# A change to a kernel

A Trainium2 kernel in raw Bass. Each change is traced through the code before it is run; then its result is given, and at the end why.

## The inputs

From the reference program:

~~~python
kernel_name = 'mk_adj_preln_d4_adj_128_f2ca2a'
~~~

The reference program's inputs, by name, type and shape:

~~~text
x: float32 [64, 256, 128]
adj: float32 [64, 256, 256]
L0_gnn_W: float32 [128, 128]
L0_gnn_b: float32 [128]
L1_gnn_att_w: float32 [256]
L1_gnn_att_b: float32 []
L2_gnn_W1: float32 [256, 128]
L2_gnn_b1: float32 [128]
L2_gnn_g1: float32 [128]
L2_gnn_be1: float32 [128]
L2_gnn_W2: float32 [256, 128]
L2_gnn_b2: float32 [128]
L2_gnn_g2: float32 [128]
L2_gnn_be2: float32 [128]
L3_gnn_ws0: float32 [128, 128]
L3_gnn_bs0: float32 [128]
L3_gnn_wd0: float32 [128, 128]
L3_gnn_bd0: float32 [128]
L3_gnn_wn0: float32 [128, 128]
L3_gnn_bn0: float32 [128]
L3_gnn_wu0: float32 [384, 128]
L3_gnn_bu0: float32 [128]
L3_gnn_ws1: float32 [128, 128]
L3_gnn_bs1: float32 [128]
L3_gnn_wd1: float32 [128, 128]
L3_gnn_bd1: float32 [128]
L3_gnn_wn1: float32 [128, 128]
L3_gnn_bn1: float32 [128]
L3_gnn_wu1: float32 [384, 128]
L3_gnn_bu1: float32 [128]
L3_gnn_ws2: float32 [256, 128]
L3_gnn_bs2: float32 [128]
L3_gnn_wd2: float32 [256, 128]
L3_gnn_bd2: float32 [128]
L3_gnn_wn2: float32 [256, 128]
L3_gnn_bn2: float32 [128]
L3_gnn_wu2: float32 [384, 128]
L3_gnn_bu2: float32 [128]
L3_gnn_ws3: float32 [384, 128]
L3_gnn_bs3: float32 [128]
L3_gnn_wd3: float32 [384, 128]
L3_gnn_bd3: float32 [128]
L3_gnn_wn3: float32 [384, 128]
L3_gnn_bn3: float32 [128]
L3_gnn_wu3: float32 [384, 128]
L3_gnn_bu3: float32 [128]
~~~

## The kernel

This version passes the check below. Parts that the changes do not touch are left out, as marked.

~~~python
from contextlib import ExitStack
import concourse.bass as bass
from concourse import mybir
P = 128
ALU = mybir.AluOpType
ACT = mybir.ActivationFunctionType
AX = mybir.AxisListType
F32 = mybir.dt.float32
BF16 = mybir.dt.bfloat16
I32 = mybir.dt.int32
U32 = mybir.dt.uint32
B, N, D = 64, 256, 128
NB = N // P
GB = 4
GROUPS = B // GB
LN_EPS = 1e-5
# ... lines 17 to 21 left out
    def sb(self, name, shape, dtype=F32):
        return self.stack.enter_context(self.nc.sbuf_tensor(self.prefix + name, shape, dtype))
# ... lines 24 to 40 left out
        loaded, consts, turned, copied, folded, kept, widened, biased, stored = (
            s.sem(n) for n in ("loaded", "consts", "turned", "copied", "folded", "kept", "widened", "biased", "stored"))
# ... lines 43 to 77 left out
        ident, neg_half = keep["ident"], keep["neg_half"]
# ... lines 79 to 153 left out
EXP_TABLES = "exp_and_others"
GELU_TABLES = "gelu_and_others"
RANKS = 21
SLOTS = N + 8
CHUNKS = -(-SLOTS // P)
UNITS = GB * NB
HALF = UNITS // 2
BY_ACT = 6
LOWEST = -3.4028235e38
RING = 4
# ... lines 164 to 166 left out
class Plan:
    def __init__(self, nc, start):
        self.nc, self.at, self.number = nc, start, 0
    def take(self, size):
        first = self.at
        self.at += -(-size // 32) * 32
        return first
    def view(self, name, shape, first, dtype=F32):
        return self.nc.alloc_sbuf_tensor_at("v_" + name, shape, dtype, offset=first)
    def sb(self, name, shape, dtype=F32):
        size = 2 if dtype == BF16 else 4
        for n in shape[1:]:
            size *= n
        return self.view(name, shape, self.take(size), dtype)
def network(nc, w, keep, out):
    with ExitStack() as stack:
        s = Scope(nc, stack, "n_")
        ident, neg_half, bc = keep["ident"], keep["neg_half"], keep["broadcast"]
        plan = Plan(nc, keep["free_from"])
# ... lines 186 to 191 left out
# ... lines 192 to 198 stand in the diff
        W1c, b1c = keep["W1"], bc["L2_gnn_b1"]
        ident16 = plan.sb("ident16", [P, P], BF16)
# ... lines 201 to 209 left out
        at = plan.take(UNITS * D * 4)
# ... lines 211 to 214 left out
        at = plan.take(UNITS * D * 4)
# ... lines 216 to 218 left out
        at = plan.take(GB * 2 * NB * N * 4)
# ... lines 220 to 222 left out
        at = plan.take(GB * NB * N * 4)
        total = plan.view("total", [P, GB, NB * N], at)
        onehot = plan.view("onehot", [P, 2, NB, UNITS * P], at, BF16)
        upd = plan.view("upd", [P, UNITS, D], at)
        unormed = plan.view("unormed", [P, UNITS, D], at + UNITS * D * 4)
# ... lines 228 to 235 stand in the diff
        rowT, colA = adjT3, adj_l3
        fT = plan.sb("fT", [P, GB, 3, N])
        at = plan.take(GB * NB * 2 * D * 4)
# ... lines 239 to 243 left out
        stats = plan.sb("stats", [P, UNITS, 6])
        mv = plan.sb("mv", [P, UNITS, 2])
# ... lines 246 to 259 left out
        n_slots = plan.sb("n_slots", [1, GROUPS], I32)
# ... lines 261 to 264 left out
        nstats = plan.sb("nstats", [P, UNITS, 6])
# ... lines 266 to 272 stand in the diff
        clamped = plan.sb("clamped", [P, GB, 2, NB])
# ... lines 274 to 278 left out
        names = ("consts", "w1_ready",
# ... lines 280 to 283 left out
                 "lns_ready", "cols_ready", "cols_turned", "rows_kept", "gate_made", "pair_made", "square_ready",
# ... lines 285 to 291 stand in the diff
                 "diag_ready", "diag2_ready", "summed", "z_made", "z_ready", "msg_ready", "agg_done", "agg_kept",
                 "upd_made", "upd_read", "upd_var_ready", "upd_rstd_ready", "upd_scaled", "upd_shifted", "x2_ready",
                 "mv3_ready", "var3_ready", "rstd3_ready", "h3_ready", "h3_turned", "h3_kept", "adj3_turned",
                 "adjT3_kept", "row_squared", "col_squared", "summed3", "clamped3", "inv_ready", "norms_spread",
                 "scaled3", "sd_made", "sd_kept", "f_made", "f_kept", "f_turned", "x_ready")
        sem = {n: s.sem(n) for n in names}
# ... lines 298 to 303 left out
        bank_b = s.psum("bank_b", [P, 2, 512])
        bank_c = s.psum("bank_c", [P, 2, 512])
        bank_d = s.psum("bank_d", [P, 2, 512])
# ... lines 307 to 312 stand in the diff
        ps_norms = [bank_d[:, i].rearrange("p (k n) -> p k n", k=NB) for i in range(2)]
# ... lines 314 to 332 left out
                sp.sem_inc(keep["held"], 1)
# ... lines 334 to 341 left out
                    sp.wait_ge(sem["index_ready"], g + 2)
                    sp.sem_inc(keep["held"], 1)
# ... lines 344 to 346 left out
                    sp.sem_inc(keep["held"], 1)
                    sp.wait_ge(sem["signed"], (g + 3) * (2 * UNITS))
                    sp.sem_inc(keep["held"], 1)
                    sp.wait_ge(sem["adj_turned"], (g + 3) * GB)
                    sp.sem_inc(keep["held"], 1)
# ... lines 352 to 355 left out
                        sp.sem_inc(keep["held"], 1)
# ... lines 357 to 360 left out
                        sp.sem_inc(keep["held"], 1)
# ... lines 362 to 384 left out
        def _(pool):
            nc.gpsimd.memset(half[:], 0.5)
# ... lines 387 to 393 stand in the diff
                nc.gpsimd.memset(cols[:, :, q, c:c + 3], -0.5 if q == 1 else 1.0)
            nc.gpsimd.affine_select(out=ident16[:], in_=ident16[:], compare_op=ALU.not_equal, fill=1.0, base=0,
                                    pattern=[[-1, P]], channel_multiplier=1)
            pool.drain().then_inc(sem["consts"], 1)
            minus_half = neg_half[:, 0:UNITS]
            count = pool.alloc_register("before_pool")
            pool.sem_inc(sem["diag2_ready"], 1)
            pool.sem_inc(sem["prstd_ready"], 1)
            pool.sem_inc(sem["z_ready"], 2)
            pool.reg_mov(count, 0)
            def layer0_powers(z_):
                pool.wait_ge(sem["var0_ready"], z_ + 1)
                nc.gpsimd.tensor_tensor(rstd[:], var[:], minus_half, ALU.pow).then_inc(sem["rstd0_ready"], 1)
# ... lines 407 to 411 left out
            def split_m(a):
                done = pool.snap(a * GB)
                pool.wait_ge(sem["nvar_ready"], a + 1)
                nc.gpsimd.tensor_tensor(nrstd[:], nvar[:], minus_half, ALU.pow).then_inc(sem["nrstd_ready"], 1)
                for b in range(GB):
                    units = of(b)
# ... lines 418 to 421 left out
            def slots(g):
                pool.wait_ge(sem["slots_ready"], g + 1)
                n = pool.value_load(n_slots[0:1, bass.ds(g, 1)], min_val=7, max_val=N)
                pairs = pool.snap((n + 1) // 2)
                before = pool.snap(count)
                def shift(par, steps, half_):
                    units = slice(half_ * HALF, (half_ + 1) * HALF)
                    pool.wait_ge(sem["z_made"], steps * 2 + (half_ + 1))
                    nc.gpsimd.tensor_tensor(z[par][:, units], z[par][:, units], wide(bc["L2_gnn_be1"])[:, units],
                                            ALU.add).then_inc(sem["z_ready"], 1)
                def diagonals(par, steps, slot):
                    pool.wait_ge(sem["summed"], steps * 2 + 2)
                    for u in range(BY_ACT, UNITS):
                        ins = nc.gpsimd.tensor_tensor(diag[par][:, u], ident[:],
# ... lines 436 to 449 stand in the diff
                with pool.Fori(1, pairs) as i:
# ... lines 451 to 454 left out
                after = pool.snap(count)
# ... lines 456 to 458 left out
            def mix(g, l1=True, l0=True, l3=True, u=True):
                a, z_, t = g + 1, g + 2, g - 1
                if l1:
                    done = pool.snap(a * GB)
                    pool.wait_ge(sem["pc_ready"], a + 1)
                    nc.gpsimd.tensor_tensor(small["pn"][:], small["pc"][:], half[:], ALU.pow).then_inc(sem["pn_ready"], 1)
                    nc.gpsimd.tensor_tensor(small["rpn"][:], small["pc"][:], minus_half, ALU.pow).then_inc(sem["rpn_ready"], 1)
                if l0:
                    pool.wait_ge(sem["var0_ready"], z_ + 1)
                    nc.gpsimd.tensor_tensor(rstd[:], var[:], minus_half, ALU.pow).then_inc(sem["rstd0_ready"], 1)
                if u:
                    pool.wait_ge(sem["upd_var_ready"], g + 1)
                    nc.gpsimd.tensor_tensor(nrstd[:], nvar[:], minus_half, ALU.pow).then_inc(sem["upd_rstd_ready"], 1)
                if l3:
                    for i in range(2):
                        pool.wait_ge(sem["clamped3"], t * 2 + (i + 1))
                        nc.gpsimd.tensor_tensor(inv[:, 2 * i:2 * i + 2], clamped[:, 2 * i:2 * i + 2], neg_half[:, 0:4 * NB].rearrange(
                            "p (b a k) -> p b a k", b=2, a=2), ALU.pow).then_inc(sem["inv_ready"], 1)
# ... lines 477 to 482 stand in the diff
                if l1:
# ... lines 484 to 487 left out
                    for b in range(GB):
                        pool.wait_ge(sem["ln_ready"], done + (b + 1))
                        nc.gpsimd.tensor_tensor(total[:, b], pair[:, b, 0], pair[:, b, 1], ALU.add).then_inc(sem["total_ready"], 1)
                if u:
                    pool.wait_ge(sem["mv3_ready"], g + 1)
                    pool.sem_inc(keep["held"], 1)
                    nc.gpsimd.tensor_scalar(var3[:], mv3[:, :, 1], LN_EPS, 1.0, ALU.add, ALU.mult).then_inc(sem["var3_ready"], 1)
# ... lines 495 to 515 left out
            mix(GROUPS, l1=False, l0=False, u=False)
# ... lines 517 to 525 stand in the diff
                where = bass.ds(z_ * UNITS + u, 1)
# ... lines 527 to 555 left out
            def squares(t, b):
# ... lines 557 to 566 left out
                nc.scalar.activation(adjT3[:, b], ps_l3[b % 2], ACT.Copy).then_inc(sem["adjT3_kept"], 1)
            def keep_sd(t, l, b):
                act.wait_ge(sem["sd_made"], t * (4 * GB) + (l * GB + b + 1))
                if l == 0:
                    act.wait_ge(x_stored[b], t * 16)
                nc.scalar.activation(sd[:, b], ps_l3[b % 2], ACT.Copy).then_inc(sem["sd_kept"], 1)
            def keep_f(t, l, b):
                act.wait_ge(sem["f_made"], t * (4 * GB) + (l * GB + b + 1))
                nc.scalar.activation(fT[:, b, L3_SLOT[l + 1]], ps_f[b % 2], ACT.Tanh,
                                     bias=keep["l3_c"][:, l:l + 1]).then_inc(sem["f_kept"], 1)
            def seed(par, half_):
                units = slice(half_ * HALF, (half_ + 1) * HALF)
                nc.scalar.activation(ps_m[par][:, units], own[:, units], ACT.Copy).then_inc(sem["seeded"], 1)
# ... lines 580 to 590 stand in the diff
                nc.scalar.activation(hT2[:], ps_m[0].rearrange("p (b k) d -> p b (k d)", b=GB), ACT.Relu)\
                    .then_inc(sem["h2_kept"], 1)
                act.wait_ge(sem["onehot_ready"], first_ahead + 1)
                keep_spread(g, first_ahead + 1)
            def split_m(a):
                done = act.snap(a * GB)
                def keep_hi(b):
                    act.wait_ge(sem["m_made"], done + (b + 1))
                    nc.scalar.activation(parts[:, of(b), 0], node_terms(b)[:, :, 0], ACT.Copy).then_inc(sem["hi_ready"], 1)
                def keep_mid(b):
                    act.wait_ge(sem["rest_ready"], done + (b + 1))
                    nc.scalar.activation(parts[:, of(b), 1], m[:, of(b)], ACT.Copy).then_inc(sem["mid_ready"], 1)
# ... lines 603 to 612 left out
                for par in range(2):
# ... lines 614 to 622 stand in the diff
                    act.wait_ge(sem["z_ready"], steps * 2 + (half_ + 1))
                    act.wait_ge(sem["summed"], steps * 2 + (half_ + 1))
                    nc.scalar.activation(msg[par][:, units], z[par][:, units], ACT.Gelu).then_inc(sem["msg_ready"], 1)
# ... lines 626 to 650 left out
                after = act.snap(count)
# ... lines 652 to 656 left out
            def mix(g, l1=True, l0=True, l3=True, u=True):
# ... lines 658 to 681 left out
                    act.wait_ge(sem["agg_done"], g + 1)
# ... lines 683 to 696 left out
# ... lines 697 to 702 stand in the diff
                    act.preload_act_table_set(SIGMOID_TABLES)
# ... lines 704 to 735 left out
                if l3:
                    keep_sd(t, 2, 0)
                    keep_sd(t, 2, 1)
                if l0:
                    layer0_keep_sums(z_)
# ... lines 741 to 769 stand in the diff
# ... lines 770 to 788 left out
        def _(dve):
# ... lines 790 to 802 left out
            count = dve.alloc_register("before_dve")
            dve.sem_inc(sem["z_made"], 2)
            dve.reg_mov(count, 0)
            def nodes(z_):
                first = dve.snap((z_ % RING) * GB)
                return ring[:, bass.ds(first, GB)].rearrange("p b k d -> p (b k) d")
            def split(first):
                two = slice(first, first + 2)
# ... lines 811 to 816 left out
            def layernorm_sums(xg, stat, mean_var):
                for u in range(UNITS):
                    v.bn_stats(stat[:, u], xg[:, u])
                dve.drain()
                for u in range(UNITS):
                    ins = v.bn_aggr(mean_var[:, u], stat[:, u])
                return ins
            def layer0_stats(z_):
                dve.wait_ge(x_in, z_ * 16 + 16)
                dve.sem_inc(keep["held"], 1)
# ... lines 827 to 829 left out
            def layer0_eps(z_):
                dve.wait_ge(sem["degree_ready"], z_ + 1)
                v.tensor_scalar(degree_eps[:], degree[:], L0_EPS, None, ALU.add).then_inc(sem["eps_ready"], 1)
            def layer0_normed(z_):
                dve.wait_ge(sem["rstd0_ready"], z_ + 1)
                xg = nodes(z_)
# ... lines 836 to 838 left out
            def layer0_scaled(z_):
# ... lines 840 to 844 left out
            def layer0_z(z_):
                for b in range(GB):
                    dve.wait_ge(sem["out_made"], z_ * GB + (b // 2 * 2 + 2))
                    for k in range(NB):
                        u = b * NB + k
                        v.scalar_tensor_tensor(z0[:, u], quarter(b)[:, k * P:(k + 1) * P],
                                               norm[:, u:u + 1], bc["L0_gnn_b"][:], ALU.mult, ALU.add)
                dve.drain()
                for b in range(GB):
# ... lines 854 to 860 stand in the diff
                    v.scalar_tensor_tensor(xg[:, of(b)], z0_low[:, of(b)], -1.0, normed[:, of(b)], ALU.add, ALU.add)\
# ... lines 862 to 868 stand in the diff
                dve.wait_ge(sem["signed"], a * (2 * UNITS) + 2 * UNITS)
                group = bass.ds(a * UNITS, UNITS)
# ... lines 871 to 874 left out
                v.tensor_reduce(needed_p[:], needed[:], AX.X, ALU.max).then_inc(sem["needed_ready"], 1)
            def keep_slots(a):
                dve.wait_ge(sem["needed_turned"], a + 1)
                v.tensor_reduce(needed_g[:], bank_b[0:1, 1, 0:P], AX.X, ALU.max)
# ... lines 879 to 889 stand in the diff
                def eight(r, more):
                    for u in units:
                        v.max(top[:, u], adj_x[:, u])
                    dve.drain()
                    for u in units:
                        v.max_index(top_at[:, u], top[:, u], adj_x[:, u])
                    v.tensor_copy(value[:, these, bass.ds(r * 8, 8)], top[:, these])
                    dve.drain()
                    if more:
                        for u in units:
# ... lines 900 to 913 stand in the diff
                dve.drain().then_inc(sem["normed_ready"], 1)
            def split_nodes(a):
                for b in range(GB):
# ... lines 917 to 919 left out
                    v.tensor_tensor(own[:, of(b)], node_terms(b)[:, :, 1], b1c[:].rearrange(
                        "p (a d) -> p a d", a=1).broadcast_to((P, NB, D)), ALU.add).then_inc(sem["own_ready"], 1)
# ... lines 922 to 926 left out
            def slots(g):
                n = dve.value_load(n_slots[0:1, bass.ds(g, 1)], min_val=7, max_val=N)
                pairs = dve.snap((n + 1) // 2)
                before = dve.snap(count)
# ... lines 931 to 935 left out
                def dve_step(par, step, first=False):
# ... lines 937 to 954 stand in the diff
                with dve.Fori(1, pairs) as i:
                    for par in range(2):
                        dve_step(par, dve.snap(before + (i * 2 + par)))
                dve.reg_add(count, count, pairs * 2)
# ... lines 959 to 965 stand in the diff
                a, z_, t = g + 1, g + 2, g - 1
                def first_features():
                    dve.wait_ge(sem["rstd1_ready"], a + 1)
                    xg = nodes(a)
# ... lines 970 to 996 left out
                    v.tensor_tensor(sm["at"], sm["ln_a"], sm["ln_b"], ALU.subtract)
# ... lines 998 to 1004 left out
                    v.tensor_tensor(sm["at"], lr[:, :, 1], sm["scale"], ALU.mult)
                    dve.drain()
                    v.tensor_scalar(whole[:, 3], sm["at"], keep["attb"][:, 0:1], None, ALU.add)
# ... lines 1008 to 1012 left out
                def update_stats():
# ... lines 1014 to 1019 left out
                    v.tensor_scalar(nvar[:], nmv[:, :, 1], LN_EPS, None, ALU.add).then_inc(sem["upd_var_ready"], 1)
# ... lines 1021 to 1026 left out
                def update_x():
                    xg = nodes(g)
                    dve.wait_ge(sem["upd_shifted"], g + 1)
                    v.tensor_tensor(xg, xg, scaled[:], ALU.add).then_inc(sem["x2_ready"], 1)
# ... lines 1031 to 1045 stand in the diff
                                    ALU.max).then_inc(sem["clamped3"], 1)
# ... lines 1047 to 1053 left out
                def clamp_pair(b):
                    dve.wait_ge(sem["pair_made"], a * GB + (b + 1))
                    v.tensor_scalar(pair[:, b, 0], bank_b[:, 0], -2.0, MIN_NORM, ALU.mult, ALU.max).then_inc(sem["square_ready"], 1)
                    dve.wait_ge(sem["square_ready"], a * GB + (b + 1))
                    v.tensor_tensor(pair[:, b, 1], pair[:, b, 0], bank_b[:, 1], ALU.add).then_inc(sem["pair_read"], 1)
                def clamp_den(b):
                    dve.wait_ge(sem["pair_read"], a * GB + (b + 1))
# ... lines 1061 to 1066 left out
                def clip():
                    for b in range(GB):
                        dve.wait_ge(sem["s_ready"], a * GB + (b + 1))
                        v.tensor_scalar(pair[:, b, 0], pair[:, b, 0], MAX_TANH, None, ALU.min).then_inc(sem["u_clipped"], 1)
                def coefficients():
                    for b in range(GB):
                        dve.wait_ge(sem["artanh_ready"], a * GB + (b + 1))
                        v.tensor_tensor(pair[:, b, 0], pair[:, b, 0], pair[:, b, 1], ALU.subtract)
                    dve.drain()
                    for b in range(GB):
                        dve.wait_ge(sem["coef_ready"], a * GB + (b + 1))
                        v.scalar_tensor_tensor(total[:, b], pair[:, b, 0], 0.5, total[:, b], ALU.mult, ALU.mult)
                    dve.drain()
                    for b in range(GB):
                        dve.wait_ge(sem["gated"], a * GB + (b + 1))
                        v.tensor_tensor(pair[:, b, 0], total[:, b], gate[:, b], ALU.mult).then_inc(sem["c_ready"], 1)
                def tangents():
# ... lines 1084 to 1149 left out
                def store_output(b):
                    dve.wait_ge(sem["f_turned"], t * GB + (b + 1))
                    first = dve.snap((t % RING) * GB + b)
                    v.tensor_tensor(xout[:, b, :, 0], ring[:, bass.ds(first, 1)].rearrange("p a k d -> p (a k) d"),
                                    ps_out[b % 2].rearrange("p (k d) -> p k d", k=NB),
                                    ALU.add).then_inc(sem["x_ready"], 1)
# ... lines 1156 to 1194 left out
                if l0:
                    layer0_scaled(z_)
                if l1:
                    clamp_pair(3)
# ... lines 1199 to 1230 stand in the diff
            mix(0, l3=False)
            with dve.Fori(1, GROUPS - 2) as g:
# ... lines 1233 to 1240 left out
        def _(pe):
# ... lines 1242 to 1249 stand in the diff
                    pe.wait_ge(sem["adjT_kept"], z_ * GB + (b - 1))
# ... lines 1251 to 1272 left out
                ins.then_inc(sem["spread_made"], 1)
# ... lines 1274 to 1283 stand in the diff
                    for u in range(half_ * HALF, (half_ + 1) * HALF):
# ... lines 1285 to 1324 left out
                after = pe.snap(count)
# ... lines 1326 to 1330 left out
                ins.then_inc(sem["agg_done"], 1)
            def mix(g, l1=True, l0=True, l3=True, u=True):
                a, z_, t = g + 1, g + 2, g - 1
                after = pe.snap(count)
# ... lines 1335 to 1394 left out
                def turn_output(b):
                    pe.wait_ge(sem["f_kept"], t * (4 * GB) + (3 * GB + max(b + 1, b % 2 + 3)))
                    if b >= 2:
                        pe.wait_ge(sem["x_ready"], t * GB + (b - 1))
                    for k in range(NB):
                        ins = nc.tensor.transpose(ps_out[b % 2][:, k * P:(k + 1) * P],
                                                  fT[:, b, L3_SLOT[4], k * P:(k + 1) * P], ident[:])
                    ins.then_inc(sem["f_turned"], 1)
# ... lines 1403 to 1430 left out
                    pe.wait_ge(sem["needed_ready"], a + 1)
                    nc.tensor.transpose(bank_b[0:1, 1, 0:P], needed_p[:], ident[:]).then_inc(sem["needed_turned"], 1)
# ... lines 1433 to 1448 left out
                def pair_terms(b):
                    if b:
                        pe.wait_ge(sem["pair_read"], a * GB + b)
                    right = rows[0:RANKS, b, 0]
                    for kj in range(NB):
                        acc = bank_b[:, 0, kj * N:(kj + 1) * N]
                        nc.tensor.matmul(acc, hT[:, b, kj * P:(kj + 1) * P], hT[:, b], start=True, stop=False)
                        nc.tensor.matmul(acc, rows[0:RANKS, b, 1, kj * P:(kj + 1) * P], right, start=False, stop=True)
                        ins = nc.tensor.matmul(bank_b[:, 1, kj * N:(kj + 1) * N],
                                               rows[0:RANKS, b, 3, kj * P:(kj + 1) * P], right, start=True, stop=True)
# ... lines 1459 to 1465 stand in the diff
                        pe.wait_ge(sem["sigmoid_ready"], a * GB + GB)
                    pe.wait_ge(sem["c_ready"], a * GB + (b + 1))
                    for ki in range(NB):
                        for kj in range(NB):
                            ins = nc.tensor.matmul(ps_s[b][:, ki * (D + 1):(ki + 1) * (D + 1)],
# ... lines 1471 to 1486 stand in the diff
                    pe.wait_ge(sem["normed_ready"], a + 1)
                    for i in range(UNITS):
                        ins = nc.tensor.transpose(ps_m[0][:, i], normed[:, i], ident[:])
# ... lines 1490 to 1495 stand in the diff
                    for b in range(GB):
                        for k in range(NB):
# ... lines 1498 to 1503 stand in the diff
                            ins = nc.tensor.matmul(ps_m[i][:, c * HALF:(c + 1) * HALF], zero16[:, 0:P], zero16[:],
                                                   start=True, stop=False, skip_group_check=True)
                    ins.then_inc(sem["bits_set"], 1)
                if u or l3:
                    pe.wait_ge(sem["z_made"], after * 2 + 2)
                if l3:
                    pe.wait_ge(sem["h3_ready"], t + 1)
# ... lines 1511 to 1541 left out
                    spread_norms(3)
# ... lines 1543 to 1558 stand in the diff
                        l3_sd(1, b)
# ... lines 1560 to 1578 left out
                if l3:
                    for b in range(GB):
                        l3_f(2, b)
# ... lines 1582 to 1601 stand in the diff
                    pe.wait_ge(sem["upd_read"], g + 1)
# ... lines 1603 to 1625 left out
        keep = {
            "ident": s.sb("ident", [P, P]), "neg_half": s.sb("neg_half", [P, 16]),
            "ones16": s.sb("ones16", [P, P], BF16),
            "broadcast": bc,
            "held": s.sem("held"),
            "W0": s.sb("W0", [P, D]), "att2": s.sb("att2", [P, 2]), "attb": s.sb("attb", [P, 1]),
# ... lines 1632 to 1656 left out
~~~

## The check

Each version is built for the chip and then run in the instruction-level simulator with its race detector on. The run must end, and the outputs must be finite and agree with the reference within bounds. A version can fail by a data race, a semaphore race, a deadlock, NaN or inf, wrong values, a read of memory that it has not written, or a refusal by the build. The simulator fills memory that was never written with NaN and refuses most reads of bytes that still belong to an earlier tile. The race detector takes semaphore waits and drains, with what follows from them, as order. Queue order serves between TensorE's matmuls and transposes, except in the row-tile case below; on another engine it does not order a compute instruction's write after an earlier compute instruction's read, whatever the distance. It also counts as data races, when nothing orders them, two engines on one PSUM bank and 32-partition quadrant, reads included; two matmuls from different row tiles of one tiling mode into one bank and quadrant; and two Pool instructions in which different Q7 cores both read or both write the same 16 partitions, the cores being counted from each operand's start partition. A wait on an engine's compute instruction covers its earlier compute instructions. Most reads of SBUF or PSUM bytes last written under another tensor's name are refused, padding included.

## Change 1, to the kernel above

~~~diff
--- before.py
+++ after.py
@@ -192,7 +192,9 @@
         sign_sums = plan.sb("sign_sums", [P, 2, B * NB])
         value = plan.sb("value", [P, UNITS, SLOTS])
         indexT = plan.sb("indexT", [P, CHUNKS, UNITS * P], BF16)
-        parts = plan.sb("parts", [P, UNITS, 3, D], BF16)
+        at = plan.take(UNITS * 3 * P * 2)
+        parts = plan.view("parts", [P, UNITS, 3, D], at, BF16)
+        index = plan.view("index", [P, UNITS, CHUNKS * P], at, BF16)
         own = plan.sb("own", [P, UNITS, D])
         hT2 = plan.sb("hT2", [P, GB, N])
         h3 = plan.sb("h3", [P, GB, NB, D])
@@ -228,8 +230,7 @@
         at = plan.take(GB * NB * N * 4)
         gate = plan.view("gate", [P, GB, NB * N], at)
         diag = [plan.view(f"diag{i}", [P, UNITS, D], at + i * UNITS * D * 4) for i in range(2)]
-        at = plan.take(UNITS * CHUNKS * P * 4)
-        index = plan.view("index", [P, UNITS, CHUNKS * P], at)
+        at = plan.take(GB * 4 * N * 2 + UNITS * D * 4)
         rows = plan.view("rows", [32, GB, 4, N], at, BF16)
         scaled = plan.view("scaled", [P, UNITS, D], at + GB * 4 * N * 2)
         adjT3 = plan.sb("adjT3", [P, GB, NB, N])
@@ -266,7 +267,7 @@
         nmv = plan.sb("nmv", [P, UNITS, 2])
         nvar = plan.sb("nvar", [P, UNITS])
         nrstd = plan.sb("nrstd", [P, UNITS])
-        pstats = plan.sb("pstats", [P, UNITS // 2, 2, 3])
+        pstats = plan.sb("pstats", [P, 2, UNITS // 2, 2, 3])
         pvar = plan.sb("pvar", [P, UNITS])
         prstd = plan.sb("prstd", [P, UNITS])
         sums = plan.sb("sums", [P, GB, 2, NB])
@@ -285,7 +286,7 @@
                  "pair_read", "pair_clamped", "ln_ready", "diff_ready", "total_ready", "s_ready", "coef_ready",
                  "u_clipped", "artanh_ready", "sigmoid_ready", "gated", "c_ready", "s_made", "s_read", "norm2_ready",
                  "norm1_ready", "targ_ready", "th_ready", "x1_ready",
-                 "needed_ready", "needed_turned", "slots_ready", "index_ready", "index_turned", "index_kept",
+                 "index_cleared", "needed_ready", "needed_turned", "slots_ready", "index_ready", "index_turned", "index_kept",
                  "nvar_ready", "nrstd_ready", "normed_ready", "h2_turned", "h2_kept", "m_made", "own_ready", "hi_ready",
                  "rest_ready", "mid_ready", "parts_ready", "bits_set", "seeded",
                  "spread_made", "spread_kept", "onehot_ready", "gathered", "stats_done", "pvar_ready", "prstd_ready",
@@ -307,6 +308,7 @@
         ps_spread = bank_a[:].rearrange("p c n -> p (c n)")
         flat_agg = bank_d[:].rearrange("p c n -> p (c n)")
         ps_agg = flat_agg.rearrange("p (b n) -> p b n", b=GB)
+        ps_index = bank_b[:].rearrange("p c n -> p (c n)")
         ps_m = [t[:].rearrange("p c (u d) -> p (c u) d", d=D) for t in (bank_b, bank_c)]
         ps_s = [bank_b[:, 0], bank_b[:, 1], bank_a[:, 0], bank_a[:, 1]]
         ps_l3 = [bank_c[:, i].rearrange("p (k n) -> p k n", k=NB) for i in range(2)]
@@ -387,7 +389,6 @@
             nc.gpsimd.memset(cols[:], 0.0)
             nc.gpsimd.memset(ident16[:], 0.0)
             nc.gpsimd.memset(zero16[:], 0.0)
-            nc.gpsimd.memset(index[:], 0.0)
             nc.gpsimd.iota(node_of[:], [[P, NB]], base=0, channel_multiplier=1, allow_small_or_imprecise_dtypes=True)
             pool.drain()
             for q, c in ((0, 0), (0, 6), (1, 3), (2, 9)):
@@ -436,14 +437,12 @@
                                                       value[:, u, bass.ds(slot, 1)].broadcast_to((P, P)), ALU.mult)
                     ins.then_inc(sem["diag2_ready"], 1)
                 def pool_step(par, step, slot, first=False):
-                    for half_ in range(2):
-                        units = slice(half_ * HALF, (half_ + 1) * HALF)
-                        if not first:
-                            shift(1 - par, step, half_)
-                        pool.wait_ge(sem["pvar_ready"], step * 2 + (half_ + 1))
-                        nc.gpsimd.tensor_tensor(prstd[:, units], pvar[:, units], minus_half[:, units],
-                                                ALU.pow).then_inc(sem["prstd_ready"], 1)
                     if not first:
+                        shift(1 - par, step, 0)
+                    pool.wait_ge(sem["pvar_ready"], step + 1)
+                    nc.gpsimd.tensor_tensor(prstd[:], pvar[:], minus_half, ALU.pow).then_inc(sem["prstd_ready"], 1)
+                    if not first:
+                        shift(1 - par, step, 1)
                         diagonals(1 - par, step, slot - 1)
                 pool_step(0, before, 0, first=True)
                 pool_step(1, pool.snap(before + 1), 1)
@@ -477,6 +476,11 @@
                 if u:
                     pool.wait_ge(sem["upd_scaled"], g + 1)
                     nc.gpsimd.tensor_tensor(scaled[:], scaled[:], wide(bc["L2_gnn_be2"]), ALU.add).then_inc(sem["upd_shifted"], 1)
+                if l1:
+                    if u:
+                        pool.wait_ge(sem["agg_done"], g + 1)
+                        pool.sem_inc(keep["held"], 1)
+                    nc.gpsimd.memset(index[:], 0.0).then_inc(sem["index_cleared"], 1)
                 if l0:
                     pool.wait_ge(sem["eps_ready"], z_ + 1)
                     nc.gpsimd.tensor_tensor(norm[:], degree_eps[:], minus_half, ALU.pow).then_inc(sem["norm_ready"], 1)
@@ -517,9 +521,13 @@
         @block.scalar
         def _(act):
             count = act.alloc_register("before_act")
+            n_pairs = act.alloc_register("pairs_act")
+            kept = act.alloc_register("chunks_act")
             act.sem_inc(sem["msg_ready"], 6)
             act.sem_inc(sem["diag_ready"], 1)
+            act.sem_inc(sem["index_kept"], 1)
             act.reg_mov(count, 0)
+            act.reg_mov(kept, 0)
             def count_signs(z_, u):
                 if u >= 1:
                     act.wait_ge(sem["signed"], (z_ * UNITS + (u - 1)) * 2 + 2)
@@ -580,11 +588,18 @@
             def keep_spread(g, ahead):
                 act.wait_ge(sem["spread_made"], ahead + (g + 1))
                 nc.scalar.activation(spread[:], ps_spread, ACT.Copy).then_inc(sem["spread_kept"], 1)
-            def keep_index(g, before):
-                for c in range(CHUNKS):
-                    act.wait_ge(sem["index_turned"], g * CHUNKS + (c + 1))
-                    nc.scalar.activation(indexT[:, c], ps_spread, ACT.Copy).then_inc(sem["index_kept"], 1)
-                keep_spread(g, act.snap(before + g * 2))
+            def load_slots(a):
+                act.wait_ge(sem["slots_ready"], a + 1)
+                n = act.value_load(n_slots[0:1, bass.ds(a, 1)], min_val=7, max_val=N)
+                act.reg_mov(n_pairs, (n + 1) // 2)
+            def keep_index():
+                chunks = act.snap((act.snap(n_pairs) * 2 + P + 2) // P)
+                first = act.snap(kept)
+                with act.Fori(0, chunks) as c:
+                    act.wait_ge(sem["index_turned"], first + c + 1)
+                    nc.scalar.activation(indexT[:, bass.ds(c, 1)].rearrange("p a n -> p (a n)"), ps_index,
+                                         ACT.Copy).then_inc(sem["index_kept"], 1)
+                act.reg_add(kept, kept, chunks)
             def start_slots(g, before):
                 first_ahead = act.snap(before + g * 2)
                 act.wait_ge(sem["h2_turned"], g + 1)
@@ -614,9 +629,7 @@
                     seed(par, 0)
                     seed(par, 1)
             def slots(g):
-                act.wait_ge(sem["slots_ready"], g + 1)
-                n = act.value_load(n_slots[0:1, bass.ds(g, 1)], min_val=7, max_val=N)
-                pairs = act.snap((n + 1) // 2)
+                pairs = act.snap(n_pairs)
                 before = act.snap(count)
                 def gelu(par, steps, half_):
                     units = slice(half_ * HALF, (half_ + 1) * HALF)
@@ -697,6 +710,8 @@
                 if l3:
                     keep_sd(t, 0, 2)
                     keep_sd(t, 0, 3)
+                if l1:
+                    load_slots(a)
                 if l0:
                     layer0_degrees(z_)
                 if l1:
@@ -741,29 +756,36 @@
                 if l3:
                     keep_sd(t, 2, 2)
                     keep_sd(t, 2, 3)
-                    for b in range(GB):
-                        keep_f(t, 2, b)
                 if l1:
                     act.preload_act_table_set(LN_EXP_TABLES)
                     for b in range(GB):
                         act.wait_ge(sem["u_clipped"], a * GB + (b + 1))
                         nc.scalar.activation(pair[:, b, 1], pair[:, b, 0], ACT.Ln, bias=1.0, scale=-1.0)
                         nc.scalar.activation(pair[:, b, 0], pair[:, b, 0], ACT.Ln, bias=1.0).then_inc(sem["artanh_ready"], 1)
+                    act.preload_act_table_set(EXP_TABLES)
+                if l3:
+                    for b in range(GB):
+                        keep_f(t, 2, b)
                 if l0:
                     layer0_exp(z_)
-                act.preload_act_table_set(GELU_TABLES)
-                if l3:
-                    for b in range(GB):
-                        keep_sd(t, 3, b)
+                if l3:
+                    keep_sd(t, 3, 0)
+                    keep_sd(t, 3, 1)
+                if l1:
+                    keep_index()
+                if l3:
+                    keep_sd(t, 3, 2)
+                    keep_sd(t, 3, 3)
                 if l0:
                     signs_of(range(4, UNITS))
                 if l1:
                     act.wait_ge(sem["targ_ready"], a + 1)
                     nc.scalar.activation(small["th"][:], small["targ"][:], ACT.Tanh).then_inc(sem["th_ready"], 1)
-                    keep_index(a, act.snap(count))
+                    keep_spread(a, act.snap(act.snap(count) + a * 2))
                 if l3:
                     for b in range(GB):
                         keep_f(t, 3, b)
+                act.preload_act_table_set(GELU_TABLES)
                 if l1:
                     start_slots(a, act.snap(count))
                     split_m(a)
@@ -854,7 +876,7 @@
                     v.tensor_scalar(z0_low[:, of(b)], z0[:, of(b)], 0.0, None, ALU.min).then_inc(sem["z0_low_ready"], 1)
                 v.scalar_tensor_tensor(normed[:], z0[:], 0.0, nodes(z_), ALU.max, ALU.add)
                 dve.drain()
-            def layer0_finish(z_):
+            def layer0_moved(z_):
                 xg = nodes(z_)
                 for b in range(GB):
                     dve.wait_ge(sem["exp_ready"], z_ * GB + (b + 1))
@@ -862,7 +884,12 @@
                         .then_inc(sem["x0_ready"], 1)
                 dve.wait_ge(sem["x0_ready"], z_ * GB + GB)
                 dve.sem_inc(keep["held"], 1)
-                layernorm_sums(xg, stats, mv)
+                for u in range(UNITS):
+                    v.bn_stats(stats[:, u], xg[:, u])
+                dve.drain()
+            def layer0_variance(z_):
+                for u in range(UNITS):
+                    v.bn_aggr(mv[:, u], stats[:, u])
                 dve.drain()
                 v.tensor_scalar(var[:], mv[:, :, 1], LN_EPS, None, ALU.add).then_inc(sem["var1_ready"], 1)
             def needed_slots(a):
@@ -879,11 +906,12 @@
                 dve.drain()
                 v.tensor_scalar(n_slots[0:1, bass.ds(a, 1)], needed_g[:], 7.0, float(N), ALU.max, ALU.min)
                 dve.drain().then_inc(sem["slots_ready"], 1)
-            def take_slots(a, part_):
+            def take_slots(a, part_, between=None):
                 units = range(part_ * HALF, (part_ + 1) * HALF)
                 these = slice(part_ * HALF, (part_ + 1) * HALF)
                 for b in range(part_ * 2, part_ * 2 + 2):
                     dve.wait_ge(adjx_in[b], a * 16 + 16)
+                dve.wait_ge(sem["index_cleared"], a + 1)
                 dve.sem_inc(keep["held"], 1)
                 n = dve.value_load(n_slots[0:1, bass.ds(a, 1)], min_val=7, max_val=N)
                 full = dve.snap(((n + 1) // 2 * 2 + 10) // 8 - 1)
@@ -900,14 +928,18 @@
                             v.match_replace(adj_x[:, u], top[:, u], adj_x[:, u], LOWEST)
                     v.tensor_copy(index[:, these, bass.ds(r * 8, 8)], top_at[:, these])
                     dve.drain()
-                with dve.Fori(0, full) as r:
+                eight(0, True)
+                if between:
+                    between()
+                with dve.Fori(1, full) as r:
                     eight(r, True)
                 eight(full, False)
+            def node_stats(a):
+                layernorm_sums(nodes(a), nstats, nmv)
+                dve.drain()
+                v.tensor_scalar(nvar[:], nmv[:, :, 1], LN_EPS, None, ALU.add).then_inc(sem["nvar_ready"], 1)
             def normalise_nodes(a):
                 xg = nodes(a)
-                layernorm_sums(xg, nstats, nmv)
-                dve.drain()
-                v.tensor_scalar(nvar[:], nmv[:, :, 1], LN_EPS, None, ALU.add).then_inc(sem["nvar_ready"], 1)
                 dve.wait_ge(sem["nrstd_ready"], a + 1)
                 for u in range(UNITS):
                     v.tensor_scalar(normed[:, u], xg[:, u], nmv[:, u, 0:1], nrstd[:, u:u + 1], ALU.subtract, ALU.mult)
@@ -937,18 +969,16 @@
                     for half_ in range(2):
                         dve.wait_ge(sem["gathered"], (step + g) * 2 + (half_ + 1))
                         for two in range(half_ * (HALF // 2), (half_ + 1) * (HALF // 2)):
-                            ins = v.bn_stats(pstats[:, two].rearrange("p u c -> p (u c)"),
+                            ins = v.bn_stats(pstats[:, par, two].rearrange("p u c -> p (u c)"),
                                              ps_m[par][:, 2 * two:2 * two + 2].rearrange("p u d -> p d u"))
                         ins.then_inc(sem["stats_done"], 1)
                         if not first:
-                            dve.wait_ge(sem["prstd_ready"], step * 2 + half_)
+                            dve.wait_ge(sem["prstd_ready"], step + 1)
                             dve.wait_ge(sem["msg_ready"], step * 2 + (half_ + 1))
                             normalise(1 - par, half_)
-                        dve.wait_ge(sem["stats_done"], step * 2 + (half_ + 1))
-                        pairs_of = slice(half_ * (HALF // 2), (half_ + 1) * (HALF // 2))
-                        v.tensor_scalar(pvar[:, half_ * HALF:(half_ + 1) * HALF].rearrange("p (q u) -> p q u", u=2),
-                                        pstats[:, pairs_of, :, 2], 1.0 / D, LN_EPS, ALU.mult,
-                                        ALU.add).then_inc(sem["pvar_ready"], 1)
+                    dve.wait_ge(sem["stats_done"], step * 2 + 2)
+                    v.tensor_scalar(pvar[:].rearrange("p (q u) -> p q u", u=2), pstats[:, par, :, :, 2], 1.0 / D, LN_EPS,
+                                    ALU.mult, ALU.add).then_inc(sem["pvar_ready"], 1)
                     pick(dve.snap(step + g * 2 + 2), par)
                 dve_step(0, before, first=True)
                 dve_step(1, dve.snap(before + 1))
@@ -959,7 +989,7 @@
                 after = dve.snap(count)
                 dve.wait_ge(sem["gathered"], (after + g) * 2 + 2)
                 for half_ in range(2):
-                    dve.wait_ge(sem["prstd_ready"], after * 2 + half_)
+                    dve.wait_ge(sem["prstd_ready"], after + 1)
                     dve.wait_ge(sem["msg_ready"], after * 2 + (half_ + 1))
                     normalise(1, half_)
             def mix(g, l1=True, l0=True, l3=True, u=True):
@@ -1031,15 +1061,15 @@
                     dve.wait_ge(sem["x2_ready"], g + 1)
                     dve.sem_inc(keep["held"], 1)
                     layernorm_sums(xg, nstats, mv3).then_inc(sem["mv3_ready"], 1)
-                def last_features():
+                def last_normed(units):
                     xg = nodes(g)
                     flat = h3[:].rearrange("p b k d -> p (b k) d")
                     dve.wait_ge(sem["rstd3_ready"], g + 1)
-                    for i in range(UNITS):
+                    for i in units:
                         v.tensor_scalar(flat[:, i], xg[:, i], mv3[:, i, 0:1], rstd3[:, i:i + 1], ALU.subtract, ALU.mult)
-                    dve.drain()
-                    v.tensor_scalar(flat, flat, 0.0, None, ALU.max)\
-                        .then_inc(sem["h3_ready"], 1)
+                def last_features():
+                    dve.drain()
+                    v.tensor_scalar(h3[:], h3[:], 0.0, None, ALU.max).then_inc(sem["h3_ready"], 1)
                 def clamp_norms(i):
                     dve.wait_ge(sem["col_squared"], t * UNITS + (i + 1) * (UNITS // 2))
                     v.tensor_scalar(clamped[:, 2 * i:2 * i + 2], sums[:, 2 * i:2 * i + 2], 1e-24, None,
@@ -1199,32 +1229,42 @@
                     clamp_den(3)
                     take_slots(a, 0)
                     ratios()
+                    take_slots(a, 1, between=clip)
+                    dve.drain().then_inc(sem["index_ready"], 1)
+                if l0:
+                    layer0_z(z_)
+                if l1:
+                    coefficients()
+                if l0:
+                    layer0_moved(z_)
+                if l1:
+                    tangents()
+                if l0:
+                    layer0_variance(z_)
                 if u:
-                    last_features()
-                if l1:
-                    take_slots(a, 1)
-                    dve.drain().then_inc(sem["index_ready"], 1)
-                    clip()
-                if l0:
-                    layer0_z(z_)
-                if l1:
-                    coefficients()
-                if l0:
-                    layer0_finish(z_)
-                if l1:
-                    tangents()
+                    last_normed(range(HALF))
+                if l1:
                     move()
                     after = dve.snap(count)
                     first_ahead = dve.snap(after + a * 2)
+                    node_stats(a)
+                if u:
+                    last_normed(range(HALF, UNITS))
+                    last_features()
+                if l1:
                     normalise_nodes(a)
                     pick(first_ahead, 0)
                 if l3:
-                    for b in range(GB):
-                        store_output(b)
+                    store_output(0)
+                    store_output(1)
                 if l1:
                     split_nodes(a)
+                if l3:
+                    store_output(2)
+                    store_output(3)
+                if l1:
                     pick(first_ahead + 1, 1)
-            for piece in (layer0_stats, layer0_eps, layer0_normed, layer0_scaled, layer0_z, layer0_finish):
+            for piece in (layer0_stats, layer0_eps, layer0_normed, layer0_scaled, layer0_z, layer0_moved, layer0_variance):
                 piece(0)
             mix(-1, l3=False, u=False)
             slots(0)
@@ -1242,8 +1282,11 @@
             pe.wait_ge(sem["consts"], 1)
             pe.wait_ge(sem["w1_ready"], 1)
             count = pe.alloc_register("before_pe")
+            n_pairs = pe.alloc_register("pairs_pe")
+            turned = pe.alloc_register("chunks_pe")
             pe.sem_inc(sem["summed"], 6)
             pe.reg_mov(count, 0)
+            pe.reg_mov(turned, 0)
             def layer0_turn(z_, b):
                 pe.wait_ge(adj_in[b], z_ * 16 + 16)
                 if b >= 2:
@@ -1274,10 +1317,7 @@
             def slots(g):
                 for b in range(2):
                     nc.tensor.matmul(bank_d[:, b], zero16[:, 0:P], zero16[:], start=True, stop=False, skip_group_check=True)
-                pe.sem_inc(keep["held"], 1)
-                pe.wait_ge(sem["slots_ready"], g + 1)
-                n = pe.value_load(n_slots[0:1, bass.ds(g, 1)], min_val=7, max_val=N)
-                pairs = pe.snap((n + 1) // 2)
+                pairs = pe.snap(n_pairs)
                 before = pe.snap(count)
                 def gather(par, number, half_):
                     pe.wait_ge(sem["seeded"], number * 2 + (half_ + 1))
@@ -1459,7 +1499,7 @@
                     ins.then_inc(sem["pair_made"], 1)
                 def support(b):
                     if b < 2:
-                        pe.wait_ge(sem["pair_read"], a * GB + GB)
+                        pe.wait_ge(sem["index_kept"], pe.snap(turned) + 1)
                     elif l0:
                         pe.wait_ge(sem["z0_low_ready"], z_ * GB + GB)
                     else:
@@ -1471,16 +1511,25 @@
                                                    pair[:, b, 0, kj * N + ki * P:kj * N + (ki + 1) * P],
                                                    h[:, b * NB + kj], start=kj == 0, stop=kj == NB - 1)
                     ins.then_inc(sem["s_made"], 1)
+                def load_slots():
+                    pe.wait_ge(sem["slots_ready"], a + 1)
+                    n = pe.value_load(n_slots[0:1, bass.ds(a, 1)], min_val=7, max_val=N)
+                    pe.reg_mov(n_pairs, (n + 1) // 2)
                 def turn_index():
+                    pe.wait_ge(sem["pair_read"], a * GB + GB)
+                    pe.wait_ge(sem["index_ready"], a + 1)
+                    chunks = pe.snap((pe.snap(n_pairs) * 2 + P + 2) // P)
+                    first = pe.snap(turned)
+                    with pe.Fori(0, chunks) as c:
+                        pe.wait_ge(sem["index_kept"], first + c + 1)
+                        for i in range(UNITS):
+                            ins = nc.tensor.matmul(ps_index[:, i * P:(i + 1) * P], index[:, i, bass.ds(c * P, P)], ident16[:],
+                                                   start=True, stop=True)
+                        ins.then_inc(sem["index_turned"], 1)
+                    pe.reg_add(turned, turned, chunks)
+                def first_spread():
                     pe.wait_ge(sem["s_read"], a + 1)
-                    pe.wait_ge(sem["index_ready"], a + 1)
-                    for c in range(CHUNKS):
-                        if c:
-                            pe.wait_ge(sem["index_kept"], a * CHUNKS + c)
-                        for i in range(UNITS):
-                            ins = nc.tensor.transpose(ps_spread[:, i * P:(i + 1) * P], index[:, i, c * P:(c + 1) * P], ident[:])
-                        ins.then_inc(sem["index_turned"], 1)
-                    pe.wait_ge(sem["index_kept"], a * CHUNKS + CHUNKS)
+                    pe.wait_ge(sem["index_kept"], pe.snap(turned) + 1)
                     spread_out(0)
                 def start_slots():
                     first_ahead = pe.snap(after + a * 2)
@@ -1490,6 +1539,9 @@
                     ins.then_inc(sem["h2_turned"], 1)
                     pe.wait_ge(sem["spread_kept"], first_ahead + 1)
                     spread_out(1)
+                    if l3:
+                        turn_output(0)
+                        turn_output(1)
                     pe.wait_ge(sem["h2_kept"], a + 1)
                     if l3:
                         pe.wait_ge(sem["sd_kept"], (t + 1) * (4 * GB))
@@ -1498,6 +1550,9 @@
                             ins = nc.tensor.matmul(node_terms(b)[:, k], hT2[:, b, k * P:(k + 1) * P], W1c[:],
                                                    start=True, stop=True)
                         ins.then_inc(sem["m_made"], 1)
+                    if l3:
+                        turn_output(2)
+                        turn_output(3)
                     pe.wait_ge(sem["own_ready"], a * GB + GB)
                     for i in range(2):
                         for c in range(2):
@@ -1543,16 +1598,15 @@
                 if l1:
                     pair_terms(1)
                     gate_logits(2)
+                    pair_terms(2)
                     gate_logits(3)
+                    load_slots()
                 if l3:
                     l3_f(0, 0)
                 if l1:
-                    pair_terms(2)
+                    pair_terms(3)
                 if l3:
                     l3_f(0, 1)
-                if l1:
-                    pair_terms(3)
-                if l3:
                     l3_f(0, 2)
                     l3_f(0, 3)
                     for b in range(GB):
@@ -1582,20 +1636,22 @@
                     l3_sd(3, 0)
                     l3_sd(3, 1)
                 if l1:
+                    turn_index()
                     for b in range(GB):
                         support(b)
                 if l3:
                     l3_sd(3, 2)
                     l3_sd(3, 3)
                 if l1:
-                    turn_index()
+                    first_spread()
                 if l3:
                     for b in range(GB):
                         l3_f(3, b)
+                if l1:
+                    start_slots()
+                elif l3:
                     for b in range(GB):
                         turn_output(b)
-                if l1:
-                    start_slots()
                 if l3:
                     pe.wait_ge(sem["x_ready"], t * GB + GB)
                 elif u:
~~~

### Trace

1. Hunks in order.
- `parts` and a BF16 `index` become two views at one address.
- The old index space keeps only `rows` and `scaled`.
- `pstats` gains a parity dimension.
- Semaphore `index_cleared` is new. `ps_index` is a view of bank_b. The start-up memset of `index` is gone.
- Pool: one power per step over all units, between shift 0 and shift 1; memset of `index` in each `mix` with `l1`.
- ACT: registers `n_pairs` and `kept`, `index_kept` preset to 1, `load_slots`, a dynamic `keep_index`, moved `keep_f(t, 2)`, moved preloads and `keep_spread`.
- DVE: `layer0_finish` split in two; `take_slots` waits on `index_cleared` and takes `between`; `node_stats` split off; one `pvar` per step; `last_features` split; stores interleaved.
- PE: registers `n_pairs` and `turned`, `load_slots`, a looped `turn_index` before `support`, `first_spread`, moved pair terms and `turn_output`.

2. Space and views. `parts` is 8*3*128*2 = 6144 bytes. CHUNKS = ceil(264/128) = 3, so `index` is 8*384*2 = 6144 bytes: an exact overlay. The other take is 4*4*256*2 + 8*128*4 = 12288, as 8*3*128*4 was. `rows` takes the first 8192 bytes and `scaled` the last 4096. `pstats` grows by 96 bytes. Indices 0..255 are exact in bf16.

3. Does the memset of `index` hit live `parts`? With u true, Pool waits `agg_done >= g + 1`, which PE raises after the group's gathers; a wait covers earlier PE work. With g=-1 there are no earlier parts. DVE writes `index` only after `index_cleared >= a + 1`: mix(-1) gives 1 for a=0, mix(0) gives 2 for a=1. PE reads after `index_ready`. ACT writes `parts` of group a only after `m_made`, which follows `turn_index` on PE. The memset covers every byte under the name `index`, so untouched slots are readable.

4. Chunks. Take n=7: pairs=4, chunks=(8+130)//128=1. Take n=150: pairs=75, chunks=(150+130)//128=2. Take n=256: (256+130)//128=3. The slots covered run to at least 2*pairs+2, while picks reach 2*pairs+1. `full` for n=256 is 266//8-1=32, whose write ends at column 264 of 384, and `value` has 264 columns. For n=7, `full` is 1; if `Fori(1, full)` has no trips, `eight(1, False)` follows and slots 0..15 are done. That relies on an empty `Fori` running nothing, which only a very sparse group reaches.

5. The index handshake. The preset makes `index_kept` 1. PE for c=0 waits 1 and passes, raising `index_turned` to 1; ACT waits 1, copies, and makes it 2; PE for c=1 waits 2. With 2 chunks the end value is 3 and `turned` is 2, so `support(0)` waiting `turned + 1` = 3 needs both copies. The next group starts at first=2 and waits 3, already met. Each semaphore has one incrementing engine after its preset, so no foreign count can meet a wait.

6. Bank_b. `turn_index` writes it after `pair_read >= a*GB+GB`, that is, after DVE's last read of the pair terms. `support(0)` and `support(1)` write the same banks after the ACT copies. Bank_a is still protected: `first_spread` waits `s_read`. The matmul operands `index` and `ident16` are both bf16, the output is fp32, and each output is 128 columns within one bank.

7. Is there a cycle round the moved index work? PE: l3_f(2), l3_sd(3,0), l3_sd(3,1), turn_index, support, l3_sd(3,2), l3_sd(3,3), first_spread, l3_f(3). ACT: logarithms, keep_f(2), exp, keep_sd(3,0), keep_sd(3,1), keep_index, keep_sd(3,2), keep_sd(3,3), tanh, keep_spread, keep_f(3). These match. keep_f(2) now sits behind `u_clipped`, raised by `clip` inside `take_slots(a, 1)`. Before that DVE needs pair_terms(3), earlier on PE. `layer0_exp` needs `layer0_z`, whose `out_made` comes from PE work that the printed order has nowhere after l3_f(2). No cycle shows.

8. Slot loop counts. `prstd_ready` starts at 1 and gains 1 a step. DVE at step s waits s+1, which means step s-1 done. At s=1 it waits 2 and gets it from Pool's step 0. At s=10 it waits 11. The tail waits `after + 1`, the last step. Pool waits `pvar_ready >= step + 1` with no preset: one increment per step. `stats_done` still gains 2 a step and DVE waits 2s+2.

9. Reuse of the three small buffers. `pvar` at step s is written after `prstd_ready >= s+1`, so Pool has read step s-1. `prstd` at step s is written after `pvar_ready` s+1, and DVE's normalise precedes that increment. `pstats[:, par]` read at step s is rewritten at s+2, after the s+1 step has waited `prstd_ready >= s+2`, which rests on pvar of s. A new group's first step follows the tail wait. All ordered.

10. Does the later shift 1 stall the ring? Pool at step s needs DVE's whole step s, which needs `msg_ready >= 2s+2`. With the preset 6 that is the gelu of step s-3, whose shift Pool issued at step s-2. The lag leaves room. The loops of ACT and PE are left out; nothing printed makes gather(s) follow gelu(s-1).

11. The DVE split. `layer0_moved` ends in a drain, and `layer0_variance` then aggregates `stats` after `tangents`. `var1_ready` therefore comes later. If Pool waits on it ahead of something DVE needs before `layer0_variance`, this would lock; Pool's lines 495 to 515 are left out, so that is open. `node_stats` rewrites `nstats` after many drains since the `mv3` aggregation, and `nvar` after `upd_rstd_ready` was consumed. `last_features` drains before the maximum, and h3 is complete by then.

12. Output turns. PE: h2 transposes, spread_out(1), turn 0 and 1, node terms, turn 2 and 3. turn 2 waits `x_ready >= t*GB+1`; DVE's store 0 precedes split_nodes, so it arrives. split_nodes needs `m_made`, issued before turn 2. Stores 2 and 3 follow it, then PE's final wait t*GB+4. keep_f(3) is ahead of `start_slots` on ACT. The banks of `ps_out` are in left-out lines; the final `x_ready` wait before bank_d is zeroed fits bank_d, which spread and node terms avoid as far as shown.

13. Early slot loads. PE waits `slots_ready` before pair_terms(3), and ACT before its degrees. `keep_slots` needs `needed_turned`; its call lies in unseen lines, and `take_slots(a, 0)` proves only that it is before that point. `n_pairs` set in mix(g) for a=g+1 is used by slots(g+1), as required.

14. Tables. EXP_TABLES is preloaded after the logarithms, and the Trainium skill's "ScalarE: Activation LUTs" lists exp and tanh in that set. Gelu is preloaded before the slots.

15. Weighing. No printed line gives a fault. The open risk is a lock through Pool's unseen order (step 11) or the early loads (step 13). The riskiest new access is the Pool memset of `index` over `parts`, closed by `pool.wait_ge(sem["agg_done"], g + 1)`. The forecast is that the version should pass.

Verdict before the run: it passes the check (chance of passing: 73 in 100).

### Result

The version passed the check. It also gave the right result on a Trainium2 chip.

## Why change 1 passed

A near version read memory that it had not written, or went out of bounds:

~~~text
RuntimeError: Attempt to read data for sbuf tensor v_index_435 (id: 73) accessed memory that's potentially conflicting with
  - v_rows_436 (line 175, 
~~~

From that version to this one (the hunks that bear on the fault; one other is left out):

~~~diff
--- before.py
+++ after.py
@@ -193,5 +193,7 @@
         value = plan.sb("value", [P, UNITS, SLOTS])
         indexT = plan.sb("indexT", [P, CHUNKS, UNITS * P], BF16)
-        parts = plan.sb("parts", [P, UNITS, 3, D], BF16)
+        at = plan.take(UNITS * 3 * P * 2)
+        parts = plan.view("parts", [P, UNITS, 3, D], at, BF16)
+        index = plan.view("index", [P, UNITS, CHUNKS * P], at, BF16)
         own = plan.sb("own", [P, UNITS, D])
         hT2 = plan.sb("hT2", [P, GB, N])
@@ -229,6 +231,5 @@
         gate = plan.view("gate", [P, GB, NB * N], at)
         diag = [plan.view(f"diag{i}", [P, UNITS, D], at + i * UNITS * D * 4) for i in range(2)]
-        at = plan.take(UNITS * CHUNKS * P * 4)
-        index = plan.view("index", [P, UNITS, CHUNKS * P], at, BF16)
+        at = plan.take(GB * 4 * N * 2 + UNITS * D * 4)
         rows = plan.view("rows", [32, GB, 4, N], at, BF16)
         scaled = plan.view("scaled", [P, UNITS, D], at + GB * 4 * N * 2)
@@ -389,5 +390,4 @@
             nc.gpsimd.memset(ident16[:], 0.0)
             nc.gpsimd.memset(zero16[:], 0.0)
-            nc.gpsimd.memset(index[:], 0.0)
             nc.gpsimd.iota(node_of[:], [[P, NB]], base=0, channel_multiplier=1, allow_small_or_imprecise_dtypes=True)
             pool.drain()
@@ -477,4 +477,9 @@
                     pool.wait_ge(sem["upd_scaled"], g + 1)
                     nc.gpsimd.tensor_tensor(scaled[:], scaled[:], wide(bc["L2_gnn_be2"]), ALU.add).then_inc(sem["upd_shifted"], 1)
+                if l1:
+                    if u:
+                        pool.wait_ge(sem["agg_done"], g + 1)
+                        pool.sem_inc(keep["held"], 1)
+                    nc.gpsimd.memset(index[:], 0.0).then_inc(sem["index_cleared"], 1)
                 if l0:
                     pool.wait_ge(sem["eps_ready"], z_ + 1)
@@ -907,4 +912,5 @@
                 for b in range(part_ * 2, part_ * 2 + 2):
                     dve.wait_ge(adjx_in[b], a * 16 + 16)
+                dve.wait_ge(sem["index_cleared"], a + 1)
                 dve.sem_inc(keep["held"], 1)
                 n = dve.value_load(n_slots[0:1, bass.ds(a, 1)], min_val=7, max_val=N)
~~~

The weak place is the part of `index` that DVE never fills. `eight` writes 8 * (`full` + 1) columns, 16 for n=7, while PE reads whole 128-column chunks through `index[:, i, bass.ds(c * P, P)]`. The remaining columns must have been written under the name `index`.

The near version put the 6144-byte `index` at the same `at` as `rows`, whose 8192 bytes on 32 partitions cover it there, and cleared `index` only once at start-up. Its message names a read of `v_index_435` conflicting with `v_rows_436`; the reader is likely PE's turning matmul on unfilled columns.

Here `index` leaves `rows` and shares 6144 bytes with `parts`. `nc.gpsimd.memset(index[:], 0.0).then_inc(sem["index_cleared"], 1)` renews every byte in each `mix` with `l1`. The wait on `agg_done` puts it after the old group's use of `parts`, and `dve.wait_ge(sem["index_cleared"], a + 1)` puts it before DVE's writes.

The deciding rule is the checker's: most reads of bytes last written under another tensor's name are refused. The kernel before the change also laid a float32 `index` over `rows` with the start-up memset, but read it with `nc.tensor.transpose`, where this one uses a matmul.

The trace in hindsight. The forecast was right. Step 3 decided it: the memset covers every byte, after `agg_done` and before `index_cleared` lets DVE write. Step 1 noted that the old index space keeps only `rows` and `scaled`, but no step drew out the conflict that the near version met.



The recounts hold: 6144 bytes for both views, 1, 2 and 3 chunks for n = 7, 150 and 256, and `full` of 1 and 32. Steps 10, 11, 12 and 13 leaned on left-out lines. The pass settles for the simulator the doubts about Pool's order before `var1_ready`, the early slot loads and the `ps_out` banks. An empty `Fori(1, full)` stays not shown, since no run shows that a group had n of 12 or less.

To carry over. When a partly filled buffer moves onto space shared with another tensor, compare the columns read with the columns written for the smallest count, and check that a full write under its own name is repeated each round, after the neighbour's last reader and before the first partial write.
